# A change to a kernel

A Trainium2 kernel in Tile. Each change is traced through the code before it is run; then its result is given, and at the end why.

## The inputs

The reference program's inputs, by name, type and shape:

~~~text
x: float32 [4, 512, 256]
ctx_768: float32 [4, 64, 192]
L0_xattn_Wq: float32 [256, 256]
L0_xattn_bq: float32 [256]
L0_xattn_Wk: float32 [192, 256]
L0_xattn_bk: float32 [256]
L0_xattn_Wv: float32 [192, 256]
L0_xattn_bv: float32 [256]
L0_xattn_Wo: float32 [256, 256]
L0_xattn_bo: float32 [256]
L0_xattn_ln_g: float32 [256]
L0_xattn_ln_b: float32 [256]
L0_xattn_W1: float32 [256, 1024]
L0_xattn_b1: float32 [1024]
L0_xattn_W2: float32 [1024, 256]
L0_xattn_b2: float32 [256]
L1_xattn_Wq1: float32 [256, 1024]
L1_xattn_Wk1: float32 [256, 1024]
L1_xattn_Wv1: float32 [256, 1024]
L1_xattn_Wo1: float32 [1024, 256]
L1_xattn_bo1: float32 [256]
L1_xattn_Wq2: float32 [256, 1024]
L1_xattn_Wk2: float32 [192, 1024]
L1_xattn_Wv2: float32 [192, 1024]
L1_xattn_Wo2: float32 [1024, 256]
L1_xattn_bo2: float32 [256]
L1_xattn_Wp: float32 [256, 2048]
L1_xattn_bp: float32 [2048]
L1_xattn_Wf: float32 [1024, 256]
L1_xattn_bf: float32 [256]
L1_xattn_g1: float32 [256]
L1_xattn_b1: float32 [256]
L1_xattn_g2: float32 [256]
L1_xattn_b2: float32 [256]
L1_xattn_g3: float32 [256]
L1_xattn_b3: float32 [256]
L2_xattn_pre_w1: float32 [192, 256]
L2_xattn_pre_w2: float32 [256, 256]
L2_xattn_norm_w: float32 [4, 256]
L2_xattn_in_proj_w: float32 [4, 1024, 256]
L2_xattn_conv_w: float32 [4, 512, 4]
L2_xattn_conv_b: float32 [4, 512]
L2_xattn_x_proj_w: float32 [4, 48, 512]
L2_xattn_dt_proj_w: float32 [4, 512, 16]
L2_xattn_dt_proj_b: float32 [4, 512]
L2_xattn_A_log: float32 [4, 512, 16]
L2_xattn_D_param: float32 [4, 512]
L2_xattn_out_proj_w: float32 [4, 256, 512]
L2_xattn_final_norm_w: float32 [256]
L3_xattn_ln1_g: float32 [256]
L3_xattn_ln1_b: float32 [256]
L3_xattn_ln2_g: float32 [256]
L3_xattn_ln2_b: float32 [256]
L3_xattn_ln3_g: float32 [256]
L3_xattn_ln3_b: float32 [256]
L3_xattn_sa_wq: float32 [256, 256]
L3_xattn_sa_bq: float32 [256]
L3_xattn_sa_wk: float32 [256, 256]
L3_xattn_sa_bk: float32 [256]
L3_xattn_sa_wv: float32 [256, 256]
L3_xattn_sa_bv: float32 [256]
L3_xattn_sa_wo: float32 [256, 256]
L3_xattn_sa_bo: float32 [256]
L3_xattn_ca_wq: float32 [256, 256]
L3_xattn_ca_bq: float32 [256]
L3_xattn_ca_wk: float32 [256, 192]
L3_xattn_ca_bk: float32 [256]
L3_xattn_ca_wv: float32 [256, 192]
L3_xattn_ca_bv: float32 [256]
L3_xattn_ca_wo: float32 [256, 256]
L3_xattn_ca_bo: float32 [256]
L3_xattn_mlp_w1: float32 [1024, 256]
L3_xattn_mlp_b1: float32 [1024]
L3_xattn_mlp_w2: float32 [256, 1024]
L3_xattn_mlp_b2: float32 [256]
~~~

## The kernel

This version passes the check below. Parts that the changes do not touch are left out, as marked.

~~~python
from contextlib import ExitStack
import concourse.bass as bass
import concourse.tile as tile
from concourse import mybir
from concourse.masks import make_identity
from concourse._compat import with_exitstack
F32 = mybir.dt.float32
AF = mybir.ActivationFunctionType
ALU = mybir.AluOpType
AX = mybir.AxisListType
PSUM = bass.MemoryType.PSUM
DRAM = bass.MemoryType.DRAM
P = 128
B = 4
# ... lines 15 to 18 left out
DC = D // P
# ... lines 20 to 25 left out
EC = E // P
# ... lines 27 to 31 left out
_COLS = [
    ("l0_bq", 2), ("l0_bk", 2), ("l0_g", 2), ("l0_b", 2), ("l0_b1", 8),
    ("l1_g1", 2), ("l1_b1", 2), ("l1_g2", 2), ("l1_b2", 2), ("l1_g3", 2), ("l1_b3", 2), ("l1_bp", 16),
# ... lines 35 to 46 left out
_ROWS = ["l0_bv", "l0_bo", "l0_b2", "l1_bo1", "l1_bo2", "l1_bf", "l2_fw", "l3_bv", "l3_bo", "l3_cbv", "l3_cbo", "l3_mb2"]
_ROW = {name: i for i, name in enumerate(_ROWS)}
class Pieces:
    def __init__(self):
        self.queues = [[], [], []]
        self.front, self.prep, self.fill = self.queues
        self.norms, self.pend = [], []
        self.side, self.aside, self.busy = None, [], False
    def evict(self, norms=1):
        for ev, ps in self.pend:
            ev(ps)
        self.pend.clear()
        for _ in range(norms):
            if self.norms and next(self.norms[0], 0) == 0:
                self.norms.pop(0)
    def go_on(self, n):
        for _ in range(n):
            if self.side and next(self.side, 0) == 0:
                self.side = None
    def besides(self, psum, place, side):
        self.psum, self.place, self.side = psum, place, side
        return self
    def work_aside(self, n=1):
        for _ in range(min(n, len(self.aside))):
            mm, ev = self.aside.pop(0)
            tag, bufs = self.place
            self.pend.append((ev, mm(self.psum.tile([P, T], F32, name="ps_side", tag=tag, bufs=bufs))))
    def work(self, n=1, fill=1):
        for _ in range(n):
# ... lines 76 to 80 left out
            mm, ev, _ = q.pop(0)
            self.pend.append((ev, mm()))
    def until(self, ok):
        for _ in range(200):
            if ok():
                return
            self.evict()
# ... lines 88 to 90 left out
    def empty(self):
        return not (any(self.queues) or self.norms or self.pend or self.aside)
# ... lines 93 to 95 left out
def kernel_body(ctx: ExitStack, tc: tile.TileContext, t: dict, out: bass.AP):
    nc = tc.nc
    keep = ctx.enter_context(tc.tile_pool(name="keep", bufs=1))
# ... lines 99 to 109 left out
        at = _COL[name][0] + i
        return cols[:, at : at + n]
    def row(pool, name):
        r = pool.tile([P, D], F32, name=f"row_{name}")
        nc.scalar.dma_start(out=r, in_=t["rows"][_ROW[name]].partition_broadcast(P))
        return r
# ... lines 116 to 120 left out
    def affine(dst, src, mul=None, add=None):
# ... lines 122 to 131 left out
        else:
            nc.scalar.activation(
                dst, src, AF.Identity, scale=1.0 if mul is None else mul, bias=0.0 if add is None else add
# ... lines 135 to 155 left out
    def transposed(pool, psum, src, name, g=None, bb=None):
# ... lines 157 to 163 left out
    def ln_T(pool, psum, src, stats, b, g, bb):
# ... lines 165 to 171 left out
        return transposed(pool, psum, xn, "hT", g, bb)
# ... lines 173 to 176 left out
    def cross_kv(pool, psum, Wk, Wv, hd, bk=None, bv=None):
# ... lines 178 to 270 left out
    def prefix_pass(pool, tmp, dram, store, A, far, h63, tail, to):
        xi, zs, dt, dtx = (store[:, i * 4 * PT : (i + 1) * 4 * PT].rearrange("p (m t) -> p m t", m=EC) for i in range(4))
        def by_pe(*pairs):
            done = []
            def on(mm, ev):
# ... lines 276 to 278 left out
                def ev_on(ps):
                    ev(ps)
                    done.append(1)
                return mm_on, ev_on
            to().aside.extend(on(mm, ev) for mm, ev in pairs)
# ... lines 284 to 316 left out
        for l in range(L):
# ... lines 318 to 408 left out
            def sizes(m0):
# ... lines 410 to 418 left out
                def ev(ps):
                    for m in range(m0, m0 + 2):
                        nc.scalar.activation(
# ... lines 422 to 424 left out
                            bias=col("l2_dtb", l * EC + m),
# ... lines 426 to 444 left out
                hbs[i] = hb = tmp().tile([P, 2, PT], F32, name="phb", tag="phb", bufs=4)
# ... lines 446 to 465 left out
                    ys[m] = pool.tile([P, 2, PT], F32, name="py", tag="py", bufs=1)
# ... lines 467 to 479 left out
            if not more:
                to().side = None
# ... lines 482 to 500 left out
            if more:
                for _ in range(3):
# ... lines 503 to 517 left out
    def norm(pool, src, b, xns, bias=None, key=None, tag="xn", lag=1):
        mv = pool.tile([P, TPB, 2], F32, name="ln_mv", tag="ln_mv", bufs=3)
        rstd = pool.tile([P, TPB], F32, name="ln_rstd", tag="ln_rstd", bufs=3)
        for j in range(TPB):
            st = pool.tile([P, 6], F32, name="ln_st", tag="ln_st", bufs=4)
            nc.vector.bn_stats(out=st, in_=src[:, b * TPB + j, :])
            nc.vector.bn_aggr(out=mv[:, j, :], in_=st)
            yield
        nc.vector.tensor_scalar(rstd, mv[:, :, 1], EPS, None, ALU.add)
        nc.gpsimd.tensor_tensor(rstd, rstd, mhalf, ALU.pow)
        for _ in range(lag):
            yield
        xn = src if tag is None else pool.tile([P, TPB, D], F32, name=tag, tag=tag)
        for j in range(TPB):
            i = b * TPB + j
            nc.vector.tensor_scalar(
                xn[:, j, :], src[:, i, :], mv[:, j, 0:1], rstd[:, j : j + 1], ALU.subtract, ALU.mult
            )
            if bias is not None:
                add_bias(src, bias, i)
            if j == TPB - 1:
                xns[b if key is None else key] = xn
            yield
    def features(pool, psum, xns, hTs, b, c, ln, tag="hT"):
        def mm():
            if c == 0:
                hTs[b, 0] = pool.tile([P, DC, T], F32, name=tag, tag=tag)
            ps = psum.tile([P, T], F32, name="ps_tr", tag="pt", bufs=2)
            for j in range(TPB):
                nc.tensor.transpose(ps[:, j * P : (j + 1) * P], xns[b][:, j, c * P : (c + 1) * P], ident)
            return ps
        def ev(ps):
            if ln is None:
                nc.vector.tensor_copy(hTs[b, 0][:, c, :], ps)
            else:
                nc.vector.tensor_scalar(
                    hTs[b, 0][:, c, :], ps, col(ln[0], c), col(ln[1], c), ALU.mult, ALU.add
                )
            if c == DC - 1:
                hTs[b, 1] = True
        return mm, ev, lambda: b in xns
    def cross_stage(X, pool, psum, Kbd, Vbd, Wq, bq, Wo, W1, b1, W2, ln_q, ln_f, bias_q, bias_f, store=None, side=None, g_tiles=None):
        xns, hTs, xf, hF, qTs, pTs, ATs, outs, gTs = {}, {}, {}, {}, {}, {}, {}, {}, {}
        todo = Pieces()
        if side:
            side(todo.besides, psum, ("mi", 3))
        at = {"wo": 0, "ff": 0}
        def project(b, c):
            def mm():
                ps = psum.tile([P, T], F32, name="ps_q", tag="mi", bufs=3)
                matmul_k(ps, [(Wq[:, k, c * P : (c + 1) * P], hTs[b, 0][:, k, :]) for k in range(DC)])
# ... lines 569 to 574 left out
            return mm, ev, lambda: (b, 1) in hTs
        def queries(b):
            if ln_q is None:
                xns[b] = X[:, b * TPB : (b + 1) * TPB, :]
            todo.prep.extend(features(pool, psum, xns, hTs, b, c, ln_q) for c in range(DC))
            todo.prep.extend(project(b, c) for c in range(DC))
        def out(g, jj):
# ... lines 582 to 587 left out
            def ev(ps):
# ... lines 589 to 598 left out
                if j == TPB - 1:
                    if ln_q is None:
                        xb, n0 = outs[b], 0
                        todo.norms.append(norm(pool, xb, 0, xf, key=b, tag=None))
                    else:
                        todo.norms.append(norm(pool, X, b, xf, bias_f, tag="xf"))
                    todo.prep.extend(features(pool, psum, xf, hF, b, c, ln_f, "hF") for c in range(DC))
            return mm, ev, lambda: g in ATs
        def half(b):
            todo.until(lambda: (b, 1) in hF and at["ff"] == b)
            if g_tiles is None:
                g = pool.tile([P, FF // P, T], F32, name="gT", tag="gT")
                gTs[b] = [g[:, f, :] for f in range(FF // P)]
            else:
                gTs[b] = [g.rearrange("p c (f t) -> p (c f) t", t=T)[:, f, :] for g in g_tiles for f in range(4)]
            for f in range(FF // P):
                ps = psum.tile([P, T], F32, name="ps_f", tag="mi", bufs=3)
                matmul_k(ps, [(W1[:, c, f * P : (f + 1) * P], hF[b, 0][:, c, :]) for c in range(DC)])
                nc.scalar.activation(gTs[b][f], ps, AF.Gelu, bias=col(b1, f))
                if f % 2 == 0:
                    todo.evict(2)
                    todo.work_aside()
                    todo.go_on(1)
            todo.fill.extend(second(b, j) for j in range(TPB))
        def second(b, j):
            i = b * TPB + j
            def mm():
                ps = psum.tile([P, T], F32, name="ps_w2", tag="mi", bufs=3)
                matmul_k(ps[:, :D], [(gTs[b][f][:, j * P : (j + 1) * P], W2[:, f, :]) for f in range(FF // P)])
# ... lines 628 to 671 left out
        def through_values(g):
# ... lines 673 to 687 left out
            todo.front.extend(out(g, jj) for jj in range(2))
        with tc.manual_schedule():
            if ln_q is not None:
                for _ in norm(pool, X, 0, xns, bias_q):
                    pass
            queries(0)
            for i in range(NT + 3):
                b, j = divmod(i, TPB)
                if i < NT and j == 0:
                    if b >= 2:
                        half(b - 2)
                    if b < B - 1:
                        if ln_q is not None:
                            todo.norms.append(norm(pool, X, b + 1, xns, bias_q))
                        queries(b + 1)
                todo.evict(0)
# ... lines 704 to 710 left out
                todo.evict(3)
# ... lines 712 to 719 left out
            while todo.aside or todo.pend:
                todo.work_aside()
                todo.evict(0)
            assert todo.empty()
    def self_stage(X, pool, psum, wide, project, values, Wo, ln, bias, at_end=None, side=None):
# ... lines 725 to 731 left out
        qs, ks, Vs, xns, hTs, pTs, ATs = {}, {}, {}, {}, {}, {}, {}
        todo, pv = Pieces(), []
        if side:
            side(todo.besides, psum, ("pt", 2))
        front, prep, norms = todo.front, todo.prep, todo.norms
        evict, work, until = todo.evict, todo.work, todo.until
        at = {"chunk": -1, "pv": 0, "wo": 0}
        def projected(n, m, k):
            b, g = divmod(n, G)
            name, to = (("q", qs), ("k", ks))[k]
            def mm():
                ps = psum.tile([P, T], F32, name=f"ps_{name}", tag="mi", bufs=1)
                project(ps, k, 4 * g + m, hTs[b, 0])
# ... lines 745 to 749 left out
            return mm, ev, lambda: (b, 1) in hTs and at["chunk"] > 4 * n + m - 6
        def value(n, j):
            b, g = divmod(n, G)
            def mm():
                ps = psum.tile([P, T], F32, name="ps_v", tag="mi", bufs=1)
                values(ps, n, j, hTs[b, 0])
# ... lines 756 to 760 left out
            return mm, ev, lambda: (b, 1) in hTs and at["pv"] >= n - 1
# ... lines 762 to 774 left out
        def begin(n):
            b, g = divmod(n, G)
            if g == 0:
                prep.extend(features(pool, psum, xns, hTs, b, c, ln) for c in range(DC))
            prep.extend(projected(n, 0, k) for k in range(2))
            prep.extend(value(n, j) for j in range(TPB))
            prep.extend(projected(n, m, k) for m in range(1, 4) for k in range(2))
# ... lines 782 to 798 left out
        def softmaxed(k):
# ... lines 800 to 803 left out
            for h in range(2):
# ... lines 805 to 807 left out
                for x in range(2):
                    y = 2 * h + x
                    pr = prs[k, y] = pool.tile([P, T], F32, name="pr", tag="pr", bufs=6)
                    nc.scalar.activation(
                        pr, ps[:, x, :], AF.Exp, bias=nm[:, x : x + 1], accum_out=rs[:, y : y + 1]
# ... lines 813 to 830 left out
        def through_values(n_c):
            for _ in range(min(n_c, len(pv))):
# ... lines 833 to 852 left out
        def finish(c):
# ... lines 854 to 875 left out
            if m == 3:
                at["pv"] = n + 1
                front.extend(projected_out(n, j) for j in range(TPB))
        with tc.manual_schedule():
            for _ in norm(pool, X, 0, xns, bias):
                pass
# ... lines 882 to 884 left out
            for k in range(K + 4):
                n, r = divmod(k, SPG)
                if k < K and r == 0:
                    if n < NG - 1:
                        begin(n + 1)
                    elif at_end:
                        prep.append((lambda: None, lambda ps: at_end(), None))
                    if n % G == 0 and n // G < B - 1:
                        norms.append(norm(pool, X, n // G + 1, xns, bias, lag=6 if side else 1))
                evict()
# ... lines 895 to 904 left out
                if wide:
                    work()
                    evict(0)
                todo.go_on(1)
                through_values(lead // 2)
                evict(0)
# ... lines 911 to 914 left out
                evict()
# ... lines 916 to 920 left out
                evict(0)
                work()
                if back and (wide or (k - 1) % 2 == 1):
                    c, r1 = divmod(k - 1, spc)
                    hc = 2 * c + combos(k - 1)[0][0] // 2
                    pv.extend((hc, t4) for t4 in range(TPB))
            until(lambda: at["wo"] == NG)
            while todo.side or todo.aside or todo.pend:
                todo.work_aside()
                evict()
                todo.go_on(1)
            assert todo.empty() and not pv
    def project_T(psum, dst, W, hT, scale=None, bias=None, m0=0):
        for m in range(0, dst.shape[1], 2):
            ps = psum.tile([P, 2, T], F32, name="ps_q", tag="big")
            for k in range(2):
                at = (m0 + m + k) * P
                matmul_k(ps[:, k, :], [(W[:, c, at : at + P], hT[:, c, :]) for c in range(DC)])
            if bias is None:
                affine(dst[:, m : m + 2, :], ps, scale)
            else:
                for k in range(2):
                    b_col = col(bias, m0 + m + k)
                    if scale is None:
                        nc.vector.tensor_scalar(dst[:, m + k, :], ps[:, k, :], b_col, None, ALU.add)
                    else:
                        nc.vector.tensor_scalar(dst[:, m + k, :], ps[:, k, :], b_col, scale, ALU.add, ALU.mult)
    def add_bias(x_res, bias, i):
        nc.gpsimd.tensor_add(x_res[:, i, :], x_res[:, i, :], bias)
    def layer0(X, w8, side):
        with ExitStack() as st:
            wp = st.enter_context(tc.tile_pool(name="w0", bufs=1))
            pool = st.enter_context(tc.tile_pool(name="a0", bufs=1))
            Wkv = pool.tile([P, 2, 2, D], F32, name="Wkv", tag="hF")
            for k, name in enumerate(("L0_Wk", "L0_Wv")):
                nc.sync.dma_start(out=Wkv[:CP, k], in_=t[name].rearrange("(c p) n -> p c n", p=CP))
            Wk, Wv = Wkv[:CP, 0], Wkv[:CP, 1]
            Wq = load_w(wp, "L0_Wq", [P, DC, D])
            for b in range(B):
                nc.sync.dma_start(
                    out=X[:, b * TPB : (b + 1) * TPB, :],
                    in_=t["x"][b].rearrange("(j p) d -> p j d", p=P),
                )
            Wo = load_w(wp, "L0_Wo", [P, DC, D])
            W1 = load_w(w8, "L0_W1", [P, DC, FF], tag="w8")
            W2 = load_w(w8, "L0_W2", [P, FF // P, D], tag="w8")
            g_tiles = [w8.tile([P, DC, FF], F32, name="g0", tag="w8") for _ in range(2)]
            bv, bo, b2 = (row(wp, n) for n in ("l0_bv", "l0_bo", "l0_b2"))
            with tc.tile_pool(name="ps0k", bufs=2, space=PSUM) as psum:
                Kbd, Vbd = cross_kv(pool, psum, Wk, Wv, 16, "l0_bk", bv)
            with tc.tile_pool(name="ps0", bufs=1, space=PSUM) as psum:
                cross_stage(
                    X, pool, psum, Kbd, Vbd, Wq, "l0_bq", Wo, W1, "l0_b1", W2,
                    None, ("l0_g", "l0_b"), bo, b2, side=side, g_tiles=g_tiles,
                )
    def layer1(X, wp, w, ws, side, res):
        with ExitStack() as st:
            pool = st.enter_context(tc.tile_pool(name="a1s", bufs=1))
            psum = st.enter_context(tc.tile_pool(name="ps1s", bufs=1, space=PSUM))
            bo1 = row(pool, "l1_bo1")
            def project(ps, k, m, hT, to=None):
                if hT is not None:
                    W = w[("Wq1", "Wk1")[k]]
                    matmul_k(ps, [(W[:, c, m * P : (m + 1) * P], hT[:, c, :]) for c in range(DC)])
                else:
                    nc.scalar.activation(to, ps, AF.Identity, scale=1.0 if k else 0.125)
            def values(ps, n, j, hT, V=None):
                g = n % 2
                if hT is not None:
                    matmul_k(
                        ps, [(hT[:, c, j * P : (j + 1) * P], w["Wv1"][:, c, g * T : (g + 1) * T]) for c in range(DC)]
                    )
                    return None
                if j == 0:
                    V = pool.tile([P, TPB, T], F32, name="V", tag="V", bufs=2)
                affine(V[:, j, :], ps)
                return V
            def at_end():
                for n in ("Wk2", "Wv2"):
                    w[n] = load_l1(wp, n)
            self_stage(X, pool, psum, True, project, values, w["Wo1"], ("l1_g1", "l1_b1"), bo1, at_end=at_end, side=side)
        side.close()
        with ExitStack() as st:
            wp2 = ws.enter_context(tc.tile_pool(name="w8b", bufs=3))
            for n in ("Wq2", "Wo2", "Wf"):
# ... lines 1006 to 1011 stand in the diff
            Kbd, Vbd = cross_kv(pool, psum, w["Wk2"], w["Wv2"], 64)
            stats = ln_stats(pool, X, 0)
            for b in range(B):
                hT = ln_T(pool, psum, X, stats, b, "l1_g2", "l1_b2")
                if b < B - 1:
                    stats = ln_stats(pool, X, b + 1)
                for i in range(b * TPB, (b + 1) * TPB):
                    add_bias(X, bo2, i)
                qT = pool.tile([P, 8, T], F32, name="qT", tag="qT")
                project_T(psum, qT, w["Wq2"], hT, 0.125)
                for j in range(0, TPB, 2):
# ... lines 1023 to 1034 stand in the diff
            def mm():
                ps = psum.tile([P, T], F32, name="ps_w2", tag="o", bufs=2)
                matmul_k(
                    ps[:, :D], [(gTs[b][:, f, j * P : (j + 1) * P], w["Wf"][:, f, :]) for f in range(FF // P)]
                )
                return ps
            def ev(ps):
                nc.vector.tensor_add(X[:, i, :], ps[:, :D], X[:, i, :])
            return mm, ev, None
        def result(b, c):
            def mm():
                ps = psum.tile([P, T], F32, name="ps_tr", tag="pt", bufs=2)
                for j in range(TPB):
                    nc.tensor.transpose(ps[:, j * P : (j + 1) * P], X[:, b * TPB + j, c * P : (c + 1) * P], ident)
                return ps
            def ev(ps):
                if c:
                    nc.vector.tensor_copy(hT[:, c, b, :], ps)
                else:
# ... lines 1054 to 1068 stand in the diff
                    ps = psum.tile([P, 2, T], F32, name="ps_f", tag="big", bufs=2)
                    for k, n in ((1, "Wpg"), (0, "Wpa")):
                        matmul_k(
                            ps[:, k, :],
                            [(w[n][:, c, f * P : (f + 1) * P], hTs[b, 0][:, c, :]) for c in range(DC)],
                        )
                    ge = pool.tile([P, T], F32, name="ge", tag="ge", bufs=2)
# ... lines 1076 to 1084 stand in the diff
                if b >= B - 2:
                    for b1 in range(B - 1) if b == B - 2 else (b,):
                        todo.fill.extend(result(b1, c) for c in range(DC))
            while not todo.empty():
                todo.work(1)
                todo.evict()
    def load_l1(wp, n):
        if n in ("Wk2", "Wv2"):
            return load_w(wp, f"L1_{n}", [CP, 2, FF], CP, tag="w8")
        if n in ("Wo1", "Wo2", "Wf"):
            return load_w(wp, f"L1_{n}", [P, FF // P, D], tag="w8")
        if n in ("Wpa", "Wpg"):
            half = 0 if n == "Wpa" else FF
            return load_w(wp, f"L1_{n}", [P, DC, FF], src=t["L1_Wp"][:, half : half + FF], tag="w8")
        return load_w(wp, f"L1_{n}", [P, DC, FF], tag="w8")
    def softplus(dst, src, bias):
        nc.scalar.activation(dst, src, AF.Softplus, bias=bias)
    def layer2(hT, A, far, h63, tail, X, fw, wl, late):
        with ExitStack() as st:
            pool = st.enter_context(tc.tile_pool(name="a2", bufs=1))
            dram = st.enter_context(tc.tile_pool(name="scr", bufs=3, space=DRAM))
            psum = st.enter_context(tc.tile_pool(name="ps2", bufs=1, space=PSUM))
            NU = L * B
            PS = 2 * (NS // 2)
            US = 2 * PS
            FS = 10
            banks = [0, 1]
            held = {}
            def bank(name="m"):
                k = banks.pop(0)
                tl = psum.tile([P, T], F32, name=f"ps_{name}", tag=f"m{k}", bufs=1)
                held[id(tl)] = k, tl
                return tl
            wants = []
            def need(n, rank):
                me = (rank, n)
                while len(banks) < n + sum(k for r, k in wants if r < rank):
                    if me not in wants:
                        wants.append(me)
                    yield
                if me in wants:
                    wants.remove(me)
            def done(*tiles):
                banks.extend(held.pop(id(tl))[0] for tl in tiles)
            def load_layer(l):
                w = {
                    "x": load_w(wl, "inx", [P, DC, E], src=t["L2_in"][l][:, :E], tag="inx"),
                    "xp": load_w(wl, "xp", [P, EC, NX], src=t["L2_xp"][l], tag="xp", bufs=2),
                }
                w["dg"] = wl.tile([P, EC, 4, P], F32, name="w_dg", tag="dg")
                w["dD"] = wl.tile([P, EC, P], F32, name="w_dD", tag="dD", bufs=2)
                return w
            def load_late(l, w):
                w["z"] = load_w(wl, "inz", [P, DC, E], src=t["L2_in"][l][:, E:], tag="inz")
            units = [{} for _ in range(NU)]
            weights = {}
            def front(n):
                l, b = divmod(n, B)
                q = units[n]
                if b == 0:
                    weights[l] = load_layer(l)
                w = q["w"] = weights[l]
                h = hT[:, :, b, :]
                while n > 1 and not units[n - 2].get("hn_read"):
                    yield
                hn = q["hn"] = pool.tile([P, DC, T], F32, name="hn", tag="hn", bufs=2)
                nc.scalar.activation(hn, h, AF.Square)
                yield
                yield
                yield from need(1, 3)
                ps = bank("r")
                for i in range(TPB):
                    matmul_k(ps[:, i : i + 1], [(hn[:, c, i * P : (i + 1) * P], mean_w) for c in range(DC)])
                yield
                yield
                rstd = pool.tile([P, TPB], F32, name="rstd", tag="rstd")
                nc.vector.tensor_scalar(rstd, ps[:, :TPB], EPS, None, ALU.add)
                done(ps)
                if b == 0:
                    for m in range(EC):
# ... lines 1165 to 1198 left out
                def biased(m, cv):
                    nc.scalar.activation(xi[:, m, :], cv, AF.Identity, bias=col("l2_cb", l * EC + m))
# ... lines 1201 to 1219 left out
                to_silu.append(xi)
# ... lines 1221 to 1241 left out
                for _ in range(6 if n > 1 else 3):
# ... lines 1243 to 1247 left out
                for _ in range(3):
                    yield
                q["fronted"] = True
            def step(n, pair):
# ... lines 1252 to 1258 left out
                for i, m in enumerate(ms):
# ... lines 1260 to 1263 left out
                    nc.scalar.activation(dt2[:, i, :], ps, AF.Identity, bias=col("l2_dtb", l * EC + m))
# ... lines 1265 to 1272 left out
                for i, m in enumerate(ms):
# ... lines 1274 to 1288 left out
                    got.append((dt, dtx, h0))
                    yield
            def gate(n):
# ... lines 1292 to 1306 left out
                to_silu.append(zs)
            def gated(n, pair):
# ... lines 1309 to 1326 left out
                for c in range(DC):
# ... lines 1328 to 1333 left out
                    h = hT[:, c, b, :]
# ... lines 1335 to 1337 left out
            def tokens(b):
# ... lines 1339 to 1341 left out
                for j in range(0, TPB, 2):
                    yield from need(1, 1)
                    ps = bank("tk")
                    for k in range(2):
                        for c in range(DC):
                            nc.tensor.transpose(
                                ps[:, (2 * k + c) * P : (2 * k + c + 1) * P],
                                hT[:, c, b, (j + k) * P : (j + k + 1) * P],
# ... lines 1350 to 1362 left out
                for _ in range(4 if b < B - 1 else 1):
# ... lines 1364 to 1375 left out
            def maps(i, k):
                n, pair, s2, _ = where(i)
# ... lines 1378 to 1467 left out
            last = NU * US + 32
            active = []
            ready = [False]
            with tc.manual_schedule():
                for i in range(first, last):
# ... lines 1473 to 1475 left out
                    if 0 <= n < NU and r == 0:
                        starts.append(step(n, 1))
                    if 0 <= n < NU and r == LAG + 1:
                        starts.append(gate(n))
                    if r == PS and 0 <= n + 1 < NU:
                        starts.append(step(n + 1, 0))
                    if i in (first, first + 8) or 0 <= n < NU - 2 and r == FS:
                        active.append(front(0 if i == first else 1 if i < 0 else n + 2))
                    if (NU - B + 1) * US <= i < NU * US and r == 20:
                        active.append(tokens(n - 1 - (NU - B)))
                    if i == NU * US + 2:
                        active.append(tokens(B - 1))
# ... lines 1488 to 1534 left out
    def layer3(X, wa):
        with ExitStack() as st:
            wp = st.enter_context(tc.tile_pool(name="w3", bufs=1))
# ... lines 1538 to 1543 left out
            bv, bo, cbv, cbo, mb2 = (row(wp, n) for n in ("l3_bv", "l3_bo", "l3_cbv", "l3_cbo", "l3_mb2"))
            with tc.tile_pool(name="a3s", bufs=1) as pool, tc.tile_pool(name="ps3s", bufs=1, space=PSUM) as psum:
# ... lines 1546 to 1548 left out
                def project(ps, k, m, hT, to=None):
                    if hT is not None:
                        matmul_k(ps, [(wa["qk"[k]][:, c, m * P : (m + 1) * P], hT[:, c, :]) for c in range(DC)])
# ... lines 1552 to 1555 left out
                def values(ps, n, j, hT, V=None):
                    if hT is not None:
                        matmul_k(ps[:, :D], [(hT[:, c, j * P : (j + 1) * P], wa["v"][:, c, :]) for c in range(DC)])
# ... lines 1559 to 1567 left out
            with tc.tile_pool(name="a3c", bufs=1) as pool:
                with tc.tile_pool(name="ps3k", bufs=2, space=PSUM) as psum:
# ... lines 1570 to 1572 left out
                with tc.tile_pool(name="ps3c", bufs=1, space=PSUM) as psum:
# ... lines 1574 to 1577 left out
    hT_pool = ctx.enter_context(tc.tile_pool(name="hT_pool", bufs=1))
    hT = hT_pool.tile([P, DC, B, T], F32, name="hT_res")
# ... lines 1580 to 1587 left out
    class Beside:
        def __init__(self, stack):
            self.stack = stack
            self.pool = stack.enter_context(tc.tile_pool(name="pre", bufs=1))
            self.tmp = self.pool
            self.now = None
            store = hT.rearrange("p c b t -> p (c b t)")
# ... lines 1595 to 1601 left out
        def last(self, pool, n):
            self.tmp = pool
            for _ in range(n):
                if next(self.steps, 0) == 0:
                    return
    with ExitStack() as st:
        predram = st.enter_context(tc.tile_pool(name="prescr", bufs=2, space=DRAM))
        wp = st.enter_context(tc.tile_pool(name="w8", bufs=4))
        xp = st.enter_context(tc.tile_pool(name="X1", bufs=1))
        X = xp.tile([P, NT, D], F32, name="X")
        side = Beside(st.enter_context(ExitStack()))
        layer0(X, wp, side)
        w = {n: load_l1(wp, n) for n in ("Wq1", "Wk1", "Wv1", "Wo1")}
        layer1(X, wp, w, st, side, hT)
    with ExitStack() as st:
        xp = st.enter_context(tc.tile_pool(name="X3", bufs=1))
        X = xp.tile([P, NT, D], F32, name="X")
        fw = row(xp, "l2_fw")
        wl = st.enter_context(tc.tile_pool(name="w2", bufs=1))
# ... lines 1621 to 1628 left out
        layer2(hT, A, far[:, 0:1], h63, tail, X, fw, wl, late)
        layer3(X, wa)
def _layout(a):
# ... lines 1632 to 1639 left out
    c = {
# ... lines 1641 to 1643 left out
        "l1_g3": vec(l1["g3"]), "l1_b3": vec(l1["b3"]), "l1_bp": vec(l1["bp"]),
# ... lines 1645 to 1654 left out
    r = {
        "l0_bv": l0["bv"], "l0_bo": l0["bo"], "l0_b2": l0["b2"], "l1_bo1": l1["bo1"], "l1_bo2": l1["bo2"],
        "l1_bf": l1["bf"], "l2_fw": l2["final_norm_w"], "l3_bv": l3["sa_bv"], "l3_bo": l3["sa_bo"],
# ... lines 1658 to 1660 left out
    o = {
        "x": a["x"],
        "cols": np.concatenate([c[n] for n, _ in _COLS], axis=1),
# ... lines 1664 to 1690 left out
~~~

## The check

Each version is built for the chip and then run in the instruction-level simulator with its race detector on. The run must end, and the outputs must be finite and agree with the reference within bounds. A version can fail by a data race, a semaphore race, a deadlock, NaN or inf, wrong values, a read of memory that it has not written, or a refusal by the build. The simulator fills memory that was never written with NaN and refuses most reads of bytes that still belong to an earlier tile. Tile gives a tile its slot at its first write; tiles of one tag take their slots in the order in which the code first writes them, while other ready work may be reordered; a deadlock over slots is found when the kernel is built.

## Change 1, to the kernel above

~~~diff
--- before.py
+++ after.py
@@ -1006,6 +1006,8 @@
                 w[n] = load_l1(wp2, n)
             for n in ("Wpa", "Wpg"):
                 w[n] = load_l1(wp, n)
+            pn = ws.enter_context(tc.tile_pool(name="a1n", bufs=1))
+            bf, xns = row(pn, "l1_bf"), {}
             pool = st.enter_context(tc.tile_pool(name="a1c", bufs=1))
             psum = st.enter_context(tc.tile_pool(name="ps1c", bufs=2, space=PSUM))
             bo2 = row(pool, "l1_bo2")
@@ -1023,12 +1025,15 @@
                     cross_group(
                         pool, psum, qT, j, b, Kbd, Vbd, 64, w["Wo2"], lambda i: X[:, i, :], lambda i: X[:, i, :]
                     )
+                if b == B - 2:
+                    for _ in norm(pn, X, 0, xns, bf):
+                        pass
         with ExitStack() as st:
             pool = st.enter_context(tc.tile_pool(name="a1f", bufs=1))
             psum = st.enter_context(tc.tile_pool(name="ps1f", bufs=1, space=PSUM))
-            gated_stage(X, pool, psum, w, row(pool, "l1_bf"), side, res)
-    def gated_stage(X, pool, psum, w, bias, side, hT):
-        xns, hTs, gTs = {}, {}, {}
+            gated_stage(X, pool, pn, psum, w, xns, bf, side, res)
+    def gated_stage(X, pool, pn, psum, w, xns, bias, side, hT):
+        hTs, gTs = {}, {}
         todo = Pieces()
         def second(b, j):
             i = b * TPB + j
@@ -1054,15 +1059,13 @@
                     nc.scalar.copy(hT[:, c, b, :], ps)
             return mm, ev, None
         with tc.manual_schedule():
-            for _ in norm(pool, X, 0, xns, bias):
-                pass
-            todo.prep.extend(features(pool, psum, xns, hTs, 0, c, ("l1_g3", "l1_b3")) for c in range(DC))
+            todo.prep.extend(features(pool, psum, xns, hTs, 0, c, ("l1_g3", "l1_b3"), "hT0") for c in range(DC))
             for b in range(B):
                 todo.until(lambda: (b, 1) in hTs)
                 if b < B - 1:
-                    todo.norms.append(norm(pool, X, b + 1, xns, bias))
+                    todo.norms.append(norm(pn, X, b + 1, xns, bias))
                     todo.prep.extend(
-                        features(pool, psum, xns, hTs, b + 1, c, ("l1_g3", "l1_b3")) for c in range(DC)
+                        features(pool, psum, xns, hTs, b + 1, c, ("l1_g3", "l1_b3"), f"hT{(b + 1) % 2}") for c in range(DC)
                     )
                 gT = gTs[b] = pool.tile([P, FF // P, T], F32, name="gT", tag="gT", bufs=2)
                 for f in range(FF // P):
@@ -1076,9 +1079,9 @@
                     nc.scalar.activation(ge, ps[:, 1, :], AF.Gelu, bias=col("l1_bp", 8 + f))
                     todo.work(1)
                     nc.vector.scalar_tensor_tensor(gT[:, f, :], ps[:, 0, :], col("l1_bp", f), ge, ALU.add, ALU.mult)
-                    todo.evict(2)
-                    if f % 2 and b < B - 1:
-                        side.last(pool, 3)
+                    todo.evict(3)
+                    if f in (1, 3, 5) and b < B - 1:
+                        side.last(pool, 4)
                 if b == B - 2:
                     side.last(pool, 40)
                 todo.fill.extend(second(b, j) for j in range(TPB))
~~~

### Trace

1. Hunks in order.
 - Hunk 1: pool `a1n` (bufs=1) is entered on `ws`. `bf` (`row_l1_bf`) and an empty `xns` are made there.
 - Hunk 2: at `b == B - 2` of the cross loop, `norm(pn, X, 0, xns, bf)` is run to its end. It touches `X[:, 0:4, :]` and tags `ln_mv`, `ln_rstd`, `ln_st`, `xn` of `a1n`. The call and signature of `gated_stage` gain `pn` and `xns`.
 - Hunk 3: the norm at the head of `gated_stage` goes. Later norms use `pn`. Tag `hT` becomes `hT0`/`hT1` in `a1f`.
 - Hunk 4: `evict(2)` becomes `evict(3)`. Side steps go from 3 at f = 1, 3, 5, 7 to 4 at f = 1, 3, 5.

2. Names and arguments. The call is `gated_stage(X, pool, pn, psum, w, xns, bf, side, res)` and the signature is `(X, pool, pn, psum, w, xns, bias, side, hT)`. All nine line up, with `bias` = `bf` and `hT` = `res`. `xns` and `pn` are locals of `layer1`, so they outlive the `with` block. `features(..., ln, tag="hT")` takes its tag in eighth place, where both calls put it. `extend` consumes the generator at once, so `b` in the f-string is the current one.

3. Pool lifetimes. Is the stack order kept? `side.close()` runs before `w8b` is entered on `ws`. Then `a1n` goes on `ws`, and only after it do `a1c` and `ps1c` go on the inner stack. The inner stack closes first, with `a1n` below it. `a1f` opens and closes above `a1n`, and `ws` closes after `layer1` returns. The `xn` written in the cross block therefore still owns its bytes when `features` reads it in `gated_stage`.

4. Early norm: is X batch 0 final at that point? Its values come from `add_bias(X, bo2, i)` and the two `cross_group` calls of trip b = 0. The norm is written at the end of trip b = 2, after trips 0, 1 and 2. Trip 3 works on rows 12 to 15, and `ln_stats(pool, X, b + 1)` for batch 3 was already written in trip 2. The norm adds `bf` to rows 0 to 3 after `tensor_scalar` has read each row: `add_bias(src, bias, i)` follows the xn write in the loop. Later uses of rows 0 to 3 are `second(0, j)`, which adds the feed-forward result, and `result(0, c)`. Both want the bias in, exactly once. The removed head norm was the only other one that added it to batch 0, so it is not doubled. The body of `cross_group` is left out; its printed arguments give it row `i` only as source and destination.

5. Outside `manual_schedule` ready work may be reordered. Could the pow on gpsimd overtake the EPS add, or `add_bias` overtake the read of X? Tile tracks RAW, WAR and WAW on accesses and emits the semaphores, and these are ordinary tile accesses. On the Pool, `rstd` and `mhalf` keep each partition within one core's 16, so the Trainium skill's GPSIMD warning about partitions written by another core does not arise. All operands are SBUF, legal for gpsimd.

6. Slots of `a1n`. The tile shape needs T and TPB: `ps` [P,T] F32 uses one bank, so T = 512 is consistent and TPB = 4; DC = 2 gives D = 256.
 - The early norm takes 1 of 3 `ln_mv`, 1 of 3 `ln_rstd`, 4 of 4 `ln_st` and the single `xn`.
 - The next user is norm(1), appended at b = 0 after `todo.until(lambda: (b, 1) in hTs)`. By then both features(0) evictions are written, and so are the transposes that read xn of batch 0.
 - norm(1)'s first write of `xn` therefore waits only on earlier instructions. Each `ln_st` is released by its `bn_aggr`. No forward wait.

7. `hTs` by trips.
 - Batch 0 uses hT0 and batch 1 uses (0+1)%2 = hT1. Batch 2 uses (1+1)%2 = hT0 and batch 3 uses (2+1)%2 = hT1.
 - Norm steps: `next` 1 to 4 are the statistics, 5 is pow and lag, 6 to 9 are the xn rows, with `xns` set on the ninth. At three per f, that is 3 at f=0, 6 at f=1, 9 at f=2.
 - The earliest transposes for b+1 come at the `work(1)` of f=3, and the eviction that writes hT of b+1 at the end of f=3.
 - At that point matmuls f=4..7 of batch b are still unwritten and read `hTs[b, 0]`. Is that slot shared? No: b and b+1 have different tags.
 - The slot reused at b=1 is hT0, last read at f=7 of b=0, earlier in the code. At b=2, hT1 was last read in b=1. The changed tags thus remove a wait on later reads.

8. Does the earlier preparation starve `gT` (bufs=2)? gT of batch 2 needs second(0, 0..3) written.
 - Trip b=1 has eight `work(1)` calls. Four seconds and two features need six.
 - The queue choice lines are left out, but any choice that takes a ready item leaves at most two calls unused.
 - If features come at f=3 and 4, the seconds sit at f=0, 1, 2, 5. All are evicted by f=5, so gT of batch 0 is free before trip 2.
 - Trip 2 is the same with second(1, *).

9. The last trip. After b=2 the fill holds second(2, 0..3) and six results. Batch 3 has no norm or features, and its eight works take eight of the ten. Then four seconds and two results are added and drained in FIFO order. An `evict` follows every `work(1)`, so the add into X of second(3, 3) is written before the transposes of result(3, 0). `evict(3)` calls the pending evictions first and only then norms; with no norm it equals `evict(2)`.

10. Side steps and the resident `hT`. The prefix pass keeps `xi, zs, dt, dtx` in `hT_res`, and `result` overwrites that tile. Is the pass shortened?
 - Before: 4 × 3 × 3 trips = 36, then 40. Now: 3 × 4 × 3 trips = 36, then 40.
 - The 40 still run at `b == B - 2`, ahead of `todo.fill.extend(result(...))`.
 - The side sequence is the same in its own order; only its place among the main instructions moved. Its `tmp` tags are not the main tags. The printed one is `phb`.
 - If neither waits on a later instruction of its own, a cycle between the two would need the main work to wait on a side instruction written later, or the side work on a main one written later. The only shared tile is `hT_res`, touched by main only after the side ends. That closes the deadlock question for the printed lines.

11. PSUM in `ps1f`: `pt` 2 banks, `o` 2, `big` 2 × 2 = 4, total 8, none added. Moving transposes earlier changes neither tags nor counts. `ps1c` gains nothing, because `norm` uses no PSUM.

12. The `bf` load. It is issued by `nc.scalar.dma_start` into `a1n`, and its first reader is `add_bias` on gpsimd, much later and tracked. `a1n` may lie on bytes of the closed `pre` or `a1s` pools, so the write waits for those releases. Those readers are all earlier in the code: `side.close()` and the end of the `a1s` stack stand above it.

13. Space. `a1n` holds xn 4096 B + bf 1024 B + statistics of a few hundred bytes, so the cross phase grows by about 5.3 KiB. `a1f` loses bf, xn and statistics to `a1n` and gains one hT of 2 × 512 × 4 = 4096 B, so that phase grows by 4 KiB. The known parts there are hT_res 16, X 16, w8 32, w8b 24, gT 32, ge 4, hT 8, a1n 5.3, about 137 KiB against roughly 208 usable, beside unprinted `keep` and side tiles. The total for the cross phase cannot be formed from the printed lines.

14. Weighing. The riskiest new access is the write of hT for b+1 at f=3 while batch b is still read. It is closed by the `hT{(b + 1) % 2}` tags. Next is the early bias add to X batch 0, closed by the removal of the head norm and by trips 0 to 2 standing before it. The side count is unchanged at 36 + 40. The remaining doubt is space in the cross phase, which no printed line shows to be tight. The forecast is that the version passes.

Verdict before the run: it passes the check (chance of passing: 87 in 100).

### Result

The version passed the check. It also gave the right result on a Trainium2 chip.

## Why change 1 passed

A near version deadlocked:

~~~text
DeadlockException: Deadlock detected!
Tile hT_8960 (needed by I-8967, InstTensorScalarPtr from kernel.py::553) is waiting for a slot of tag 'hT' (without tag= or offset=, a tile's tag is its name) of pool 'a1f' (bufs=1); all of that tag's slots are held by hT_8860.
Tile pm0_8997 (needed by I-8998, InstDMACopy from kernel.py::442) is waiting for a slot of tag 'pm0' (without tag= or offset=, a tile's tag is its name) of pool 'a1f' (bufs=2); all of that tag's slots are held by pm0_8979, pm0_8988.
[cut]
~~~

From that version to this one:

~~~diff
--- before.py
+++ after.py
@@ -1060,5 +1060,5 @@
             return mm, ev, None
         with tc.manual_schedule():
-            todo.prep.extend(features(pool, psum, xns, hTs, 0, c, ("l1_g3", "l1_b3")) for c in range(DC))
+            todo.prep.extend(features(pool, psum, xns, hTs, 0, c, ("l1_g3", "l1_b3"), "hT0") for c in range(DC))
             for b in range(B):
                 todo.until(lambda: (b, 1) in hTs)
@@ -1066,5 +1066,5 @@
                     todo.norms.append(norm(pn, X, b + 1, xns, bias))
                     todo.prep.extend(
-                        features(pool, psum, xns, hTs, b + 1, c, ("l1_g3", "l1_b3")) for c in range(DC)
+                        features(pool, psum, xns, hTs, b + 1, c, ("l1_g3", "l1_b3"), f"hT{(b + 1) % 2}") for c in range(DC)
                     )
                 gT = gTs[b] = pool.tile([P, FF // P, T], F32, name="gT", tag="gT", bufs=2)
~~~

The easiest place to break is the `features` eviction for batch b+1. With `todo.evict(3)`, the nine norm steps finish at f=2. The transposes can then come at f=3, and the eviction that first writes the new tile follows at the end of f=3. Matmuls f=4..7 still read batch b's tile.

The near version had one `hT` slot. Its message matches: `hT_8960`, needed by an InstTensorScalarPtr, waits for the slot held by `hT_8860` (likely batches 1 and 0). Likely cycle: the blocked VectorE write stands ahead of the later `scalar_tensor_tensor` calls. Tag `big` has two slots, so matmuls f=4 and f=5 can run. f=6 needs the slot that f=4's `scalar_tensor_tensor` frees, so the last reads of `hT_8860` never come. The `pm0` line shows prefix-pass work stuck too; its part is cut off.

`"hT0"` and `f"hT{(b + 1) % 2}"` give adjacent batches separate slots. In the kernel before the change, `evict(2)` reached the ninth step at f=4 and the eviction at f=5. f=6 and f=7 then fitted the two `big` slots, which protected the single tag (derived from the code).

The rule, from the task's Tile notes and the message: a first write waits until the slot's holder is released.

The trace in hindsight. The forecast was right. Step 7 decided it: it counted 3, 6, 9 norm steps, placed the eviction at f=3 against reads at f=4..7, and closed it by the two tags. It did not follow the VectorE and `big` chain that makes one slot fatal. The recounts hold: 36 side steps before and after, 8 PSUM banks, ten fill items before batch 3's six, about 137 KiB for the known parts. Steps 8 and 10 rested partly on left-out queue and prefix-pass lines, step 4 on the unprinted body of `cross_group`, and step 13 left the cross-phase total open. The pass settles for this version that space suffices, that no slot cycle remains and that batch 0's early norm gives right values. The chip run also gave the right result.

To carry over. When a change makes norms finish earlier so that the next batch's tile is first written inside the current batch's loop, count which reads of the old tile still follow. Check whether those reads can finish without later work on the engine that the write would block; if not, give the two batches separate slots or keep the first write later in the loop, as `evict(2)` did.
